# Scan phase: the GpSimd step that spreads C into the block-diagonal weights, with its constant tile and start-up semaphore counts

A Trainium2 kernel in raw Bass, reviewed for correctness before it was run.

## The reference

~~~python
import numpy as np
import jax
import jax.numpy as jnp
def _softmax(x, axis=-1):
    return jax.nn.softmax(x, axis=axis)
def _gelu(x):
    return jax.nn.gelu(x, approximate=True)
def _silu(x):
    return jax.nn.silu(x)
def _sigmoid(x):
    return jax.nn.sigmoid(x)
def _layernorm(x, axis=-1, eps=1e-05):
    m = jnp.mean(x, axis=axis, keepdims=True)
    v = jnp.var(x, axis=axis, keepdims=True)
    return (x - m) / jnp.sqrt(v + eps)
def _scatter_add(tgt, idx, src, axis=0):
    return tgt.at[idx].add(src)
def _segment_sum(src, seg, n):
    return jax.ops.segment_sum(src, seg, n)
kernel_name = 'mk_cond_seq_d1_seqx_r4_8a4a62'
def setup_inputs(seed: int=0):
    np.random.seed(seed)
    _w = jnp.asarray
    def _rec_inputs():
        import jax
        import jax.numpy as jnp
        _rk = jax.random.key(seed)
        x = -0.0002928 + 1 * jax.random.normal(jax.random.fold_in(_rk, 1), (16, 256, 256), jnp.float32)
        _lenS = 256 - jax.random.randint(jax.random.fold_in(_rk, 7), (16,), 0, max(1, 256 // 4) + 1, jnp.int32)
        _lenS2 = 256 - jax.random.randint(jax.random.fold_in(_rk, 8), (16,), 0, max(1, 256 // 4) + 1, jnp.int32)
        cond_1024 = 0.000887014 + 1.03683 * jax.random.normal(jax.random.fold_in(_rk, 11), (16, 256), jnp.float32)
        return (x, cond_1024)
    x, cond_1024 = _rec_inputs()
    def _L0_cond_setup():
        import jax, jax.numpy as jnp
        import numpy as np
        B, L, D_MODEL, COND = (2, 512, 256, 256)
        D_STATE, EXPAND = (64, 2)
        D_INNER = EXPAND * D_MODEL
        MLP_H = 2 * D_MODEL
        EPS = 1e-05
        def _adaln(x, c, w, b):
            mod = (c @ w + b)[:, None, :]
            shift, scale, gate = jnp.split(mod, 3, axis=-1)
            mu = jnp.mean(x, axis=-1, keepdims=True)
            var = jnp.var(x, axis=-1, keepdims=True)
            normed = (x - mu) * jax.lax.rsqrt(var + EPS) * (1.0 + scale) + shift
            return (normed, gate)
        def _ssm(h, in_w, xproj_w, dt_bias, A_log, Dskip, out_w):
            xz = h @ in_w
            xs, z = jnp.split(xz, 2, axis=-1)
            xs = jax.nn.silu(xs)
            proj = xs @ xproj_w
            dt = jax.nn.softplus(proj[..., :D_INNER] + dt_bias)
            Bm = proj[..., D_INNER:D_INNER + D_STATE]
            Cm = proj[..., D_INNER + D_STATE:]
            A = -jnp.exp(A_log)
            def step(hst, ins):
                dt_t, B_t, C_t, x_t = ins
                dA = jnp.exp(dt_t[:, :, None] * A)
                hst = hst * dA + (dt_t * x_t)[:, :, None] * B_t[:, None, :]
                y_t = jnp.einsum('bds,bs->bd', hst, C_t)
                return (hst, y_t)
            tm = lambda a: jnp.swapaxes(a, 0, 1)
            h0 = jnp.zeros((h.shape[0], D_INNER, D_STATE), h.dtype)
            _, ys = jax.lax.scan(step, h0, (tm(dt), tm(Bm), tm(Cm), tm(xs)))
            y = jnp.swapaxes(ys, 0, 1) + xs * Dskip
            return y * jax.nn.silu(z) @ out_w
        key = jax.random.key(seed)
        ks = jax.random.split(key, 24)
        p = lambda i, shape, s=0.02: jax.random.normal(ks[i], shape, jnp.float32) * s
        inp = {'x': jax.random.normal(ks[0], (B, L, D_MODEL), jnp.float32), 'c': jax.random.normal(ks[1], (B, COND), jnp.float32), 'adaln_mamba_w': p(2, (COND, 3 * D_MODEL)), 'adaln_mamba_b': jnp.zeros((3 * D_MODEL,), jnp.float32), 'adaln_mlp_w': p(3, (COND, 3 * D_MODEL)), 'adaln_mlp_b': jnp.zeros((3 * D_MODEL,), jnp.float32), 'mlp_w1': p(4, (D_MODEL, MLP_H)), 'mlp_w2': p(5, (D_MODEL, MLP_H)), 'mlp_w3': p(6, (MLP_H, D_MODEL))}
        a_init = jnp.log(jnp.tile(jnp.arange(1, D_STATE + 1, dtype=jnp.float32), (D_INNER, 1)))
        for j, pre in enumerate(['fwd', 'bwd']):
            o = 7 + 6 * j
            inp[f'{pre}_in_w'] = p(o, (D_MODEL, 2 * D_INNER))
            inp[f'{pre}_xproj_w'] = p(o + 1, (D_INNER, D_INNER + 2 * D_STATE))
            inp[f'{pre}_dt_bias'] = jnp.zeros((D_INNER,), jnp.float32)
            inp[f'{pre}_A_log'] = a_init
            inp[f'{pre}_D'] = jnp.ones((D_INNER,), jnp.float32)
            inp[f'{pre}_out_w'] = p(o + 2, (D_INNER, D_MODEL))
        return inp
    _L0_cond_all = _L0_cond_setup()
    _L0_cond_in = {k: v for k, v in _L0_cond_all.items() if k in ('adaln_mamba_w', 'adaln_mamba_b', 'adaln_mlp_w', 'adaln_mlp_b', 'mlp_w1', 'mlp_w2', 'mlp_w3', 'fwd_in_w', 'fwd_xproj_w', 'fwd_dt_bias', 'fwd_A_log', 'fwd_D', 'fwd_out_w', 'bwd_in_w', 'bwd_xproj_w', 'bwd_dt_bias', 'bwd_A_log', 'bwd_D', 'bwd_out_w')}
    del _L0_cond_all
    return {'x': x, 'cond_1024': cond_1024, 'L0_cond_adaln_mamba_w': _L0_cond_in['adaln_mamba_w'], 'L0_cond_adaln_mamba_b': _L0_cond_in['adaln_mamba_b'], 'L0_cond_adaln_mlp_w': _L0_cond_in['adaln_mlp_w'], 'L0_cond_adaln_mlp_b': _L0_cond_in['adaln_mlp_b'], 'L0_cond_mlp_w1': _L0_cond_in['mlp_w1'], 'L0_cond_mlp_w2': _L0_cond_in['mlp_w2'], 'L0_cond_mlp_w3': _L0_cond_in['mlp_w3'], 'L0_cond_fwd_in_w': _L0_cond_in['fwd_in_w'], 'L0_cond_fwd_xproj_w': _L0_cond_in['fwd_xproj_w'], 'L0_cond_fwd_dt_bias': _L0_cond_in['fwd_dt_bias'], 'L0_cond_fwd_A_log': _L0_cond_in['fwd_A_log'], 'L0_cond_fwd_D': _L0_cond_in['fwd_D'], 'L0_cond_fwd_out_w': _L0_cond_in['fwd_out_w'], 'L0_cond_bwd_in_w': _L0_cond_in['bwd_in_w'], 'L0_cond_bwd_xproj_w': _L0_cond_in['bwd_xproj_w'], 'L0_cond_bwd_dt_bias': _L0_cond_in['bwd_dt_bias'], 'L0_cond_bwd_A_log': _L0_cond_in['bwd_A_log'], 'L0_cond_bwd_D': _L0_cond_in['bwd_D'], 'L0_cond_bwd_out_w': _L0_cond_in['bwd_out_w']}
def reference(x, cond_1024, L0_cond_adaln_mamba_w, L0_cond_adaln_mamba_b, L0_cond_adaln_mlp_w, L0_cond_adaln_mlp_b, L0_cond_mlp_w1, L0_cond_mlp_w2, L0_cond_mlp_w3, L0_cond_fwd_in_w, L0_cond_fwd_xproj_w, L0_cond_fwd_dt_bias, L0_cond_fwd_A_log, L0_cond_fwd_D, L0_cond_fwd_out_w, L0_cond_bwd_in_w, L0_cond_bwd_xproj_w, L0_cond_bwd_dt_bias, L0_cond_bwd_A_log, L0_cond_bwd_D, L0_cond_bwd_out_w):
    import jax
    import jax.numpy as jnp
    def _L0_cond_ref(x, c, adaln_mamba_w, adaln_mamba_b, adaln_mlp_w, adaln_mlp_b, mlp_w1, mlp_w2, mlp_w3, fwd_in_w, fwd_xproj_w, fwd_dt_bias, fwd_A_log, fwd_D, fwd_out_w, bwd_in_w, bwd_xproj_w, bwd_dt_bias, bwd_A_log, bwd_D, bwd_out_w):
        import jax, jax.numpy as jnp
        import numpy as np
        B, L, D_MODEL, COND = (2, 512, 256, 256)
        D_STATE, EXPAND = (64, 2)
        D_INNER = EXPAND * D_MODEL
        MLP_H = 2 * D_MODEL
        EPS = 1e-05
        def _adaln(x, c, w, b):
            mod = (c @ w + b)[:, None, :]
            shift, scale, gate = jnp.split(mod, 3, axis=-1)
            mu = jnp.mean(x, axis=-1, keepdims=True)
            var = jnp.var(x, axis=-1, keepdims=True)
            normed = (x - mu) * jax.lax.rsqrt(var + EPS) * (1.0 + scale) + shift
            return (normed, gate)
        def _ssm(h, in_w, xproj_w, dt_bias, A_log, Dskip, out_w):
            xz = h @ in_w
            xs, z = jnp.split(xz, 2, axis=-1)
            xs = jax.nn.silu(xs)
            proj = xs @ xproj_w
            dt = jax.nn.softplus(proj[..., :D_INNER] + dt_bias)
            Bm = proj[..., D_INNER:D_INNER + D_STATE]
            Cm = proj[..., D_INNER + D_STATE:]
            A = -jnp.exp(A_log)
            def step(hst, ins):
                dt_t, B_t, C_t, x_t = ins
                dA = jnp.exp(dt_t[:, :, None] * A)
                hst = hst * dA + (dt_t * x_t)[:, :, None] * B_t[:, None, :]
                y_t = jnp.einsum('bds,bs->bd', hst, C_t)
                return (hst, y_t)
            tm = lambda a: jnp.swapaxes(a, 0, 1)
            h0 = jnp.zeros((h.shape[0], D_INNER, D_STATE), h.dtype)
            _, ys = jax.lax.scan(step, h0, (tm(dt), tm(Bm), tm(Cm), tm(xs)))
            y = jnp.swapaxes(ys, 0, 1) + xs * Dskip
            return y * jax.nn.silu(z) @ out_w
        h, gate = _adaln(x, c, adaln_mamba_w, adaln_mamba_b)
        h_fwd = _ssm(h, fwd_in_w, fwd_xproj_w, fwd_dt_bias, fwd_A_log, fwd_D, fwd_out_w)
        h_bwd = jnp.flip(_ssm(jnp.flip(h, 1), bwd_in_w, bwd_xproj_w, bwd_dt_bias, bwd_A_log, bwd_D, bwd_out_w), 1)
        x = x + gate * (h_fwd + h_bwd)
        h, gate = _adaln(x, c, adaln_mlp_w, adaln_mlp_b)
        mlp_out = jax.nn.silu(h @ mlp_w1) * (h @ mlp_w2) @ mlp_w3
        return x + gate * mlp_out
    x = _L0_cond_ref(x, cond_1024, L0_cond_adaln_mamba_w, L0_cond_adaln_mamba_b, L0_cond_adaln_mlp_w, L0_cond_adaln_mlp_b, L0_cond_mlp_w1, L0_cond_mlp_w2, L0_cond_mlp_w3, L0_cond_fwd_in_w, L0_cond_fwd_xproj_w, L0_cond_fwd_dt_bias, L0_cond_fwd_A_log, L0_cond_fwd_D, L0_cond_fwd_out_w, L0_cond_bwd_in_w, L0_cond_bwd_xproj_w, L0_cond_bwd_dt_bias, L0_cond_bwd_A_log, L0_cond_bwd_D, L0_cond_bwd_out_w)
    return x
_drawn_inputs = setup_inputs
def setup_inputs(seed=0):
    import zlib
    import numpy as np
    out = dict(_drawn_inputs(seed))
    spreads = {'L0_cond_adaln_mamba_b': (0.0, 0.1),
     'L0_cond_adaln_mlp_b': (0.0, 0.1),
     'L0_cond_fwd_dt_bias': (0.0, 0.1),
     'L0_cond_fwd_D': (1.0, 0.2),
     'L0_cond_bwd_dt_bias': (0.0, 0.1),
     'L0_cond_bwd_D': (1.0, 0.2)}
    factors = {}
    for name, (base, spread) in spreads.items():
        noise = np.random.default_rng([zlib.crc32(name.encode()), seed]).standard_normal(out[name].shape)
        drawn = base * np.exp(spread * noise) if base else spread * noise
        out[name] = jnp.asarray(drawn.astype(out[name].dtype))
    for name, factor in factors.items():
        out[name] = (out[name] * factor).astype(out[name].dtype)
    return out
~~~

## The kernel before

This version failed with a data race:

~~~text
RaceCondition: Serialization hazard (Pool instruction with Q7 core 4 reading SBUF partitions 64-79 then Pool instruction with Q7 core 0 reading SBUF partitions 64-79): the earlier instruction is Pool instruction #31 and engine Pool is only synchronized with Pool instructions through #25 when the current instruction issues; two Q7 cores both reading, or both writing, the same 16 SBUF partitions at the same time can corrupt data and hang the Pool engine (seen on trn2 hardware). Make the Pool engine wait for the earlier instruction's completion before it issues the current one.
Earlier instruction:
I-3029 :  PL TensorTensor wait:S[b_scanned]>=R[Pool_tmp_3013] out=[dt.float32@b_ud_set+1536:[[2048, 128], [1, 512]]] in=[dt.float32@b_ur_set+112:[[512, 128], [128, 2], [1, 16], [0, 16]], dt.float32@b_mask_set:[[16, 128], [0, 2], [0, 16], [1, 16]]] op=AluOpType.mult  update:S[b_ud_made]++1
Current instruction:
I-3037 :  PL TensorTensor out=[dt.float32@b_cw_set+131080:[[2048, 64], [256, 4], [33, 8]]] in=[dt.float32@b_cr_set+4096:[[64, 64], [1, 32]], dt.float32@b_ones_set+2048:[[32, 64], [1, 32]]] op=AluOpType.mult  update:S[b_cw_made]++1
~~~

Parts that the change does not touch are left out, as marked.

~~~python
import concourse.bass as bass
from concourse import mybir
from contextlib import ExitStack
fp32 = mybir.dt.float32
bf16 = mybir.dt.bfloat16
ALU = mybir.AluOpType
ACT = mybir.ActivationFunctionType
BATCH, SEQ, DM = 16, 256, 256
COND = 256
DI, DS = 512, 64
MLP = 512
EPS = 1e-5
P = 128
CB = 2
CH = BATCH // CB
T = CB * SEQ
TB = T // P
MB = DM // P
CK = COND // P
JB = DI // P
DIRS = 2
PASSES = DIRS * CH
TC = 32
NCH = SEQ // TC
TT = 16
NTB = TC // TT
RT = 4
SPN = P // TT
STEPS = RT // 2 * SPN
SD = 2 * TT
QT = 4
QG = TC // QT
JP = NCH * STEPS
PAIRS = JP // 2
PW = DI + 2 * DS
SHIFT1, SCALE1, GATE1, SHIFT2, SCALE2, GATE2 = (MB * k for k in range(6))
NMOD = 6 * MB
def hold(sp, count, sem, value):
    sp.wait_ge(sem, value)
    sp.sem_inc(count, 1)
def identity_matrix(pool, tile, made, n):
    pool.memset(tile, 1.0).then_inc(made, 1)
    pool.wait_ge(made, n + 1)
    pool.affine_select(out=tile, in_=tile, compare_op=ALU.is_equal, fill=0.0, base=0,
                       pattern=[[-1, P]], channel_multiplier=1).then_inc(made, 1)
def project_phase(nc, x, cond, w_mod, b_mod, w_in, w_xp, dt_bias, mod, scr):
    ctx = ExitStack()
    with ctx:
        def sb(name, shape, dt=fp32):
            return ctx.enter_context(nc.sbuf_tensor(name, shape, dt))
        def sem(name):
            return ctx.enter_context(nc.semaphore(name))
        ident = sb("a_ident", [P, P])
        win = sb("a_win", [P, DIRS, MB, 2 * DI])
        wxp = sb("a_wxp", [P, DIRS, JB, PW])
# ... lines 56 to 76 left out
        u = sb("a_u", [P, JB, T])
        bt = sb("a_bt", [P, CB, TB // CB, CB, DS])
        ct = sb("a_ct", [DS, T])
        uT = sb("a_uT", [P, TB, DI])
        bank = [ctx.enter_context(nc.psum_tensor(f"a_bank{n}", [P, T], fp32)) for n in range(8)]
        sp_passed = sem("a_sp_passed")
        made = sem("a_made")
        loaded = sem("a_loaded")
        w_loaded = sem("a_w_loaded")
# ... lines 86 to 102 left out
        XS, Z, DT, BJ, CJ, UT = (XS0, XS1), (Z0, Z1), (DT0, DT1), (B0, B1), (C0, C1), (UT0, UT1)
        EV = JOBS - XS0
        X_BANK = (UT0 + TB - MB) % 8
        MISSING = TB
# ... lines 107 to 117 left out
        with nc.Block() as block:
            @block.gpsimd
            def _(pool):
                identity_matrix(pool, ident[:], made, 0)
                pool.memset(bt[:, :, :, :, :], 0.0).then_inc(made, 1)
            @block.sync
            def _(sp):
# ... lines 125 to 142 left out
                def put(dst, src, what):
                    sp.dma_start(dst, src).then_inc(st[what], 16)
                def rows(scratch, c, d):
                    return scratch[bass.ds(c + d * CH, 1), :, :].rearrange("a (k p) n -> p (a k) n", p=P)
                def put_x(c, d, first):
                    hold(sp, sp_passed, evac, job_evac(c, XS[d] + JB - 1, first))
                    put(rows(scr["xs"], c, d), xs[:, d, :, :], "xs")
                    hold(sp, sp_passed, evac, job_evac(c, Z[d] + JB - 1, first))
                    put(rows(scr["sz"], c, d), sz[:, :, :], "sz")
                def put_dt(c, d):
                    hold(sp, sp_passed, evac, job_evac(c, CJ[d]))
                    put(rows(scr["b"], c, d), bt[:, :, :, :, :].rearrange("p b h e s -> p (b h) (e s)"), "bc")
                    put(scr["c"][bass.ds(c + d * CH, 1), :, :].rearrange("a s t -> s (a t)"), ct[:, :], "bc")
                    hold(sp, sp_passed, dt_done, c * DIRS + (d + 1))
                    put(rows(scr["dt"], c, d), dt[:, :, :], "dt")
                def put_ut(c, d, job):
                    hold(sp, sp_passed, evac, job)
                    put(rows(scr["ut"], c, d), uT[:, :, :], "ut")
                def body(c, first, last):
                    if not last:
# ... lines 163 to 177 left out
            def _(pe):
# ... lines 179 to 187 left out
                pe.wait_ge(mod_done, 1)
                pe.wait_ge(made, 2)
                def free(c, n, first):
                    if n in (X_BANK, X_BANK + 1):
# ... lines 192 to 213 left out
                def turn_x(c):
# ... lines 215 to 217 left out
                    for k in range(MB):
                        for t in range(TB):
                            turned = nc.tensor.transpose(bank[X_BANK + k][:, t * P:(t + 1) * P],
                                                         xn[:, t, k * P:(k + 1) * P], ident[:])
                        turned.then_inc(turned_x, 1)
                def dtbc(c, d, first, next_x=False):
# ... lines 224 to 228 left out
                    for t in range(TB):
                        for k in range(JB):
                            last = nc.tensor.matmul(bank[BJ[d] % 8][:, t * DS:(t + 1) * DS],
                                                    xs[:, d, k, t * P:(t + 1) * P], wxp[:, d, k, DI:DI + DS],
                                                    start=(k == 0), stop=(k == JB - 1))
                    last.then_inc(full, 1)
                    free(c, CJ[d], first)
                    for k in range(JB):
                        last = nc.tensor.matmul(bank[CJ[d] % 8][0:DS, :], wxp[:, d, k, DI + DS:PW],
                                                xs[:, d, k, :], start=(k == 0), stop=(k == JB - 1))
                    last.then_inc(full, 1)
                def turn_u(c, job, n_u):
                    pe.wait_ge(u_done, n_u)
                    for t in range(TB):
                        n = job + t
                        free(c, n, False)
                        for j in range(JB):
                            last = nc.tensor.transpose(bank[n % 8][:, j * P:(j + 1) * P],
                                                       u[:, j, t * P:(t + 1) * P], ident[:])
                        last.then_inc(full, 1)
                def body(c, first, last):
# ... lines 250 to 262 left out
            def _(act):
                act.sem_inc(evac, EV + MISSING)
                act.wait_ge(made, 3)
                act.wait_ge(w_loaded, 16 * 3 * DIRS)
                def root(c):
# ... lines 268 to 278 left out
                def dtbc_out(c, d, next_x=False):
# ... lines 280 to 289 left out
                    for b in range(CB):
                        half = TB // CB * DS
                        last = nc.scalar.activation(bt[:, b, :, b, :], bank[BJ[d] % 8][:, b * half:(b + 1) * half]
                                                    .rearrange("p (t s) -> p t s", s=DS), ACT.Copy)
                    last.then_inc(evac, 1)
                    act.wait_ge(full, job_full(c, CJ[d]))
                    nc.scalar.activation(ct[:, :], bank[CJ[d] % 8][0:DS, :], ACT.Copy).then_inc(evac, 1)
                def exp_ln(c, d):
                    act.wait_ge(evac, job_evac(c, DT[d] + JB - 1))
# ... lines 299 to 333 left out
            def _(dve):
                dve.sem_inc(xn_done, 1)
                dve.sem_inc(u_done, 1)
                LN_LINKS, SP_LINKS = 3, 2
# ... lines 338 to 340 left out
                def norm(c, n):
# ... lines 342 to 350 left out
                    link(last, n + 2)
                    link(nc.vector.tensor_scalar(veps[:, :], mv[:, :, 1], EPS, None, ALU.add), n + 3)
                    nc.vector.reciprocal(rvar[:, :], veps[:, :]).then_inc(rvar_done, 1)
                    if start:
                        dve.wait_ge(loaded, 16 * (CK + 4))
                        dve.wait_ge(mod_ps, 1)
                        for k in range(NMOD):
                            one = 1.0 if k in (SCALE1, SCALE1 + 1, SCALE2, SCALE2 + 1) else 0.0
                            last = nc.vector.tensor_scalar(mod[:, k, :], bank[7][:, k * BATCH:(k + 1) * BATCH],
                                                           bmod[:, k:k + 1], one, ALU.add, ALU.add)
                        last.then_inc(mod_done, 1)
                        dve.wait_ge(mod_done, 1)
                        nc.vector.tensor_copy(modc[:, :, :], mod[:, :, 0:CB])
                    dve.wait_ge(rstd_done, c + 1)
                    for t in range(TB):
                        last = nc.vector.tensor_scalar(xn[:, t, :], xt[:, t, :], mv[:, t, 0:1], rstd[:, t:t + 1],
                                                       ALU.subtract, ALU.mult)
                    last.then_inc(xn_done, 1)
                def softplus(c, d, n):
                    dve.wait_ge(expln, c * 4 + (2 * d + 1))
                    link(nc.vector.tensor_scalar(wy[:, :, :], ey[:, :, :], 1.0, None, ALU.add), n + 1)
                    nc.vector.scalar_tensor_tensor(out=nd[:, :, :], in0=wy[:, :, :], scalar=-1.0, in1=ey[:, :, :],
                                                   op0=ALU.add, op1=ALU.subtract)
                    dve.wait_ge(expln, c * 4 + (2 * d + 2))
                    link(nc.vector.scalar_tensor_tensor(out=ln[:, :, :], in0=pre[:, :, :], scalar=0.0, in1=ln[:, :, :],
                                                        op0=ALU.max, op1=ALU.add), n + 2)
                    dve.wait_ge(st["dt"], (c * DIRS + (d + 1)) * 16)
                    nc.vector.tensor_tensor(dt[:, :, :], ln[:, :, :], nd[:, :, :], ALU.subtract).then_inc(dt_done, 1)
                    dve.wait_ge(dt_done, c * DIRS + (d + 1))
                def body(c, first, last):
                    n = c * (LN_LINKS + 2 * SP_LINKS) + LN_LINKS
                    softplus(c, 0, n)
                    if not first:
                        dve.wait_ge(full, job_full(c, UT1 + TB - 1))
                    nc.vector.tensor_tensor(u[:, :, :], dt[:, :, :], xs[:, 0, :, :], ALU.mult).then_inc(u_done, 1)
                    n = n + SP_LINKS
                    if not last:
                        norm(c + 1, n)
                        n = n + LN_LINKS
                    softplus(c, 1, n)
                    dve.wait_ge(full, job_full(c, UT0 + TB - 1))
                    nc.vector.tensor_tensor(u[:, :, :], dt[:, :, :], xs[:, 1, :, :], ALU.mult).then_inc(u_done, 1)
                norm(0, 0)
                chunks(dve, body)
def scan_phase(nc, a_log, scr):
    ctx = ExitStack()
    with ctx:
        def sb(name, shape, dt=fp32):
            return ctx.enter_context(nc.sbuf_tensor(name, shape, dt))
        def pb(name, shape):
            return ctx.enter_context(nc.psum_tensor(name, shape, fp32))
        def sem(name):
            return ctx.enter_context(nc.semaphore(name))
        NDA, NPR, NM, NDT = 4, 4, 4, 3
        QR = P // RT
        COLS = SD * TC
        H = COLS // 2
        ident = sb("b_ident", [P, P])
        mask = sb("b_mask", [P, TT])
        ones = sb("b_ones", [P, QT, QG])
        bmask = sb("b_bmask", [P, CB])
        ac = sb("b_ac", [P, DIRS, SPN, DS])
        aw = sb("b_aw", [P, DIRS, SPN, CB, DS])
        bw = sb("b_bw", [P, 2, NTB, CB * DS])
        ur = sb("b_ur", [P, 2, NTB, P])
        dr = sb("b_dr", [P, 2, SPN, TC])
        cr = sb("b_cr", [P, 2, QT, QG])
        ud = sb("b_ud", [P, NPR, NTB, TT, TT])
        dd = sb("b_dd", [P, NPR, TT, TC])
        dA = sb("b_dA", [P, NDA, 2, TT, TC])
        e0 = sb("b_first", [P, NM, 2, TT])
        hin = sb("b_hin", [P, NM, 2, TT])
        hs = sb("b_hs", [P, 2, DI, TC])
        cw = sb("b_cw", [P, 2, QT, QG * QR])
        ysb = sb("b_ysb", [P, 2, DI])
        u = pb("b_u", [P, 2, 2, H])
        e = [pb(f"b_ex{n}", [P, H]) for n in range(NDT)]
        y = pb("b_y", [P, DI])
        sp_passed = sem("b_sp_passed")
        made = sem("b_made")
        masked = sem("b_masked")
        a_loaded = sem("b_a_loaded")
        a_exp = sem("b_a_exp")
        a_done = sem("b_a_done")
        cleared = sem("b_cleared")
        u_loaded = [sem(f"b_u_loaded{n}") for n in range(2)]
        b_loaded = [sem(f"b_b_loaded{n}") for n in range(2)]
        d_loaded = [sem(f"b_d_loaded{n}") for n in range(2)]
        c_loaded = [sem(f"b_c_loaded{n}") for n in range(2)]
        ud_made = sem("b_ud_made")
        dd_made = sem("b_dd_made")
        cw_made = sem("b_cw_made")
        u_done = [sem(f"b_u_done{n}") for n in range(RT)]
        e_done = [sem(f"b_e_done{n}") for n in range(RT)]
        exp_done = sem("b_exp_done")
        e0_done = sem("b_e0_done")
# ... lines 447 to 453 left out
        U_DMAS, B_DMAS, D_DMAS, C_DMAS = RT * NTB, RT * NTB, RT * CB, CB
        CSTEPS = JP - STEPS
# ... lines 456 to 475 left out
        with nc.Block() as block:
            @block.sync
            def _(sp):
                for r in range(RT):
                    blk = (r + RT // 2) % RT
                    for d in range(DIRS):
                        for b in range(CB):
                            sp.dma_start(ac[r * QR + b * TT:r * QR + (b + 1) * TT, d, :, :],
                                         a_log[d][blk * P:(blk + 1) * P, :].rearrange("(v e) s -> e v s", e=TT)
                                         ).then_inc(a_loaded, 16)
                def load(p, c, first):
# ... lines 487 to 489 left out
                    if not (first and c < 2):
                        hold(sp, sp_passed, ud_made, p * PAIRS + ((c - 2) * (STEPS // 2) + STEPS // 2 + DIAG0))
                    rows = one("ut").rearrange("a (b q v t) (r d) -> r q v (a b) t d", b=CB, q=NCH, v=NTB, r=RT)
                    for r in range(RT):
                        for v in range(NTB):
                            sp.dma_start(ur[r * QR:(r + 1) * QR, n, v, :], rows[r][c][v]).then_inc(u_loaded[n], 16)
                    if not (first and c < 2):
                        hold(sp, sp_passed, dd_made, p * PAIRS + ((c - 2) * (STEPS // 2) + STEPS // 2 + DIAG0))
                    for r in range(RT):
                        blk = (r + RT // 2) % RT
                        rows = one("dt").rearrange("a (k v e) (b t) -> k b (a e) v t", k=JB, v=SPN, b=CB)[blk]
                        for b in range(CB):
                            sp.dma_start(dr[r * QR + b * TT:r * QR + (b + 1) * TT, n, :, :],
                                         rows[b][:, :, c * TC:(c + 1) * TC]).then_inc(d_loaded[n], 16)
                    if not (first and c < 2):
                        hold(sp, sp_passed, scanned, scanned_to(p, (c - 1) * STEPS - 1))
                    rows = one("b").rearrange("a (b q v t) s -> q v (a b) t s", b=CB, q=NCH, v=NTB)
                    for r in range(RT):
                        for v in range(NTB):
                            sp.dma_start(bw[r * QR:(r + 1) * QR, n, v, :], rows[c][v]).then_inc(b_loaded[n], 16)
                    if not (first and c < 2):
                        hold(sp, sp_passed, cw_made, p * (NCH * CB) + ((c - 1) * CB + CW0))
                    rows = one("c").rearrange("a s (b t) -> b (a s) t", b=CB)
                    for b in range(CB):
                        sp.dma_start(cr[b * DS:(b + 1) * DS, n, :, :].rearrange("p q g -> p (q g)"),
                                     rows[b][:, c * TC:(c + 1) * TC]).then_inc(c_loaded[n], 16)
                def store(p, c):
                    hold(sp, sp_passed, y_read, p * NCH + (c + 1 + Y0))
                    sp.dma_start(scr["y"][bass.ds(p * NCH + c, 1), :, :].rearrange("a p n -> p (a n)"),
                                 ysb[:, c % 2, :]).then_inc(y_stored, 16)
                for c in range(NCH):
                    if c >= 2:
                        store(0, c - 2)
                    load(0, c, True)
                with sp.Fori(1, PASSES) as p:
                    for c in range(NCH):
                        store(p, c - 2)
                        load(p, c, False)
                for c in range(NCH - 2, NCH + 1):
                    store(PASSES - 1, c)
                sp.wait_ge(y_stored, 16 * (PASSES * NCH + 1) + STORE0)
            @block.gpsimd
            def _(pool):
                identity_matrix(pool, ident[:], made, 0)
                for n in range(2):
                    pool.memset(cw[:, n, :, :], 0.0).then_inc(made, 1)
                pool.sem_inc(ud_made, DIAG0)
                pool.sem_inc(dd_made, DIAG0)
                pool.sem_inc(cw_made, CW0)
                pool.sem_inc(hin_made, CARRY0)
                pool.memset(ones[:, :, :], 1.0).then_inc(made, 1)
                pool.wait_ge(made, 5)
                pool.wait_ge(masked, 2)
                def turn_dt(p, i):
                    c, v = divmod(i, STEPS // 2)
                    if v == 0:
                        pool.wait_ge(d_loaded[c % 2], loaded_to(p, c, D_DMAS))
                    pool.wait_ge(scanned, scanned_to(p, 2 * (i - NPR) + 1))
                    nc.gpsimd.tensor_tensor(dd[:, i % NPR, :, :], dr[:, c % 2, v:v + 1, :].broadcast_to((P, TT, TC)),
                                            mask[:, :].unsqueeze(2).broadcast_to((P, TT, TC)), ALU.mult).then_inc(dd_made, 1)
                def turn_u(p, i):
                    c, v = divmod(i, STEPS // 2)
                    if v == 0:
                        pool.wait_ge(u_loaded[c % 2], loaded_to(p, c, U_DMAS))
                    pool.wait_ge(scanned, scanned_to(p, 2 * (i - NPR) + 1))
                    shape = (P, NTB, TT, TT)
                    nc.gpsimd.tensor_tensor(ud[:, i % NPR, :, :, :],
                                            ur[:, c % 2, :, v * TT:(v + 1) * TT].unsqueeze(3).broadcast_to(shape),
                                            mask[:, :].unsqueeze(1).unsqueeze(1).broadcast_to(shape), ALU.mult).then_inc(ud_made, 1)
                def spread_c(p, c):
                    n = c % 2
                    pool.wait_ge(c_loaded[n], loaded_to(p, c, C_DMAS))
                    pool.wait_ge(summed, p * (NCH * QT) + (c * QT + SUM0))
                    for b in range(CB):
                        rows = slice(b * DS, (b + 1) * DS)
                        first = b * QG
                        last = first + (QG - 1) * (QR + 1) + 1
                        nc.gpsimd.tensor_tensor(cw[rows, n, :, first:last:QR + 1], cr[rows, n, :, :], ones[rows, :, :],
                                                ALU.mult).then_inc(cw_made, 1)
                def carry_in(p, j):
                    c, k, kp, v = place(j)
                    pool.wait_ge(e0_done, p * (2 * CSTEPS) + 2 * (j - STEPS + 1))
                    pool.wait_ge(scanned, scanned_to(p, j - STEPS))
                    pool.wait_ge(carried, carried_to(p, j - NM))
                    nc.gpsimd.tensor_tensor(hin[:, j % NM, :, :].rearrange("p h d -> p (h d)"),
                                            e0[:, j % NM, :, :].rearrange("p h d -> p (h d)"),
                                            hs[:, (c - 1) % 2, k * SD:(k + 1) * SD, TC - 1], ALU.mult).then_inc(hin_made, 1)
                def ahead(p, i, turn, last):
                    if i < PAIRS:
                        turn(p, i)
                    elif not last:
                        turn(p + 1, i - PAIRS)
                def one_pass(p, last):
                    for i in range(PAIRS):
                        ahead(p, i + 2, turn_dt, last)
                        ahead(p, i + 1, turn_u, last)
                        if i % (STEPS // 2) == STEPS // 2 - 2:
                            spread_c(p, i // (STEPS // 2))
                        if i >= STEPS // 2:
                            carry_in(p, 2 * i)
                            carry_in(p, 2 * i + 1)
                turn_dt(0, 0)
                turn_dt(0, 1)
                turn_u(0, 0)
                with pool.Fori(0, PASSES - 1) as p:
                    one_pass(p, False)
                one_pass(PASSES - 1, True)
            @block.scalar
            def _(act):
                act.sem_inc(exp_done, EXP0)
                act.sem_inc(y_read, Y0)
                act.sem_inc(y_stored, STORE0)
                act.wait_ge(a_loaded, 16 * RT * DIRS * CB)
                nc.scalar.activation(ac[:, :, :, :], ac[:, :, :, :], ACT.Exp).then_inc(a_exp, 1)
                act.wait_ge(cleared, 1)
                def decay(p, j):
                    c, k, kp, v = place(j)
                    act.wait_ge(scanned, scanned_to(p, j - NDA))
                    if c:
                        act.wait_ge(hin_made, hin_to(p, j - NM))
                    for h in range(2):
                        unit = 2 * j + h
                        src = e[bank_of(unit)][:, :].rearrange("p (d t) -> p d t", t=TC)
                        act.wait_ge(e_done[2 * (1 - kp) + h], p * (JP // 2) + (j // 2 + 1))
                        if c:
                            nc.scalar.activation(e0[:, j % NM, h, :], src[:, :, 0], ACT.Exp).then_inc(e0_done, 1)
                        nc.scalar.activation(dA[:, j % NDA, h, :, 1:TC], src[:, :, 1:TC], ACT.Exp).then_inc(exp_done, 1)
                def read_y(p, c):
                    act.wait_ge(summed, p * (NCH * QT) + (c * QT + QT + SUM0))
                    act.wait_ge(y_stored, p * (NCH * 16) + (c * 16 - 16 + STORE0))
                    nc.scalar.activation(ysb[:, c % 2, :].rearrange("p (k v d) -> p v k d", k=RT, v=SPN),
                                         y[:, :].rearrange("p (v k d) -> p v k d", k=RT, v=SPN), ACT.Copy).then_inc(y_read, 1)
                def one_pass(p):
                    for j in range(JP):
                        decay(p, j)
                        if j % STEPS == STEPS - 3:
                            read_y(p, j // STEPS)
                with act.Fori(0, PASSES) as p:
                    one_pass(p)
                read_y(PASSES - 1, NCH)
            @block.vector
            def _(dve):
                dve.sem_inc(scanned, SCAN0)
                nc.vector.memset(dA[:, :, :, :, 0:1], 0.0).then_inc(cleared, 1)
                nc.vector.memset(hs[:, 1, :, :], 0.0).then_inc(cleared, 1)
                nc.vector.memset(aw[:, :, :, :, :], 0.0).then_inc(cleared, 1)
                dve.wait_ge(made, 2)
                same = ident[:, :].rearrange("p (m e) -> p e m", e=TT)
                nc.vector.tensor_reduce(mask[:, :], same, mybir.AxisListType.X, ALU.add).then_inc(masked, 1)
                same = ident[:, :].rearrange("p (g b e) -> p b g e", b=CB, e=TT)
                nc.vector.tensor_reduce(bmask[:, :], same, mybir.AxisListType.XY, ALU.add).then_inc(masked, 1)
                dve.wait_ge(masked, 2)
                dve.wait_ge(cleared, 3)
                dve.wait_ge(a_exp, 1)
                for b in range(CB):
                    nc.vector.tensor_scalar(aw[:, :, :, b, :], ac[:, :, :, :], bmask[:, b:b + 1], -1.0,
                                            ALU.mult, ALU.mult).then_inc(a_done, 1)
                def scan(p, j):
                    c, k, kp, v = place(j)
                    if k == 0:
                        dve.wait_ge(summed, p * (NCH * QT) + (c * QT + SUM0))
                    dve.wait_ge(exp_done, exped_to(p, 2 * j + 1))
                    for h in range(2):
                        dve.wait_ge(u_done[2 * kp + h], p * (JP // 2) + (j // 2 + 1))
                    if c:
                        dve.wait_ge(carried, carried_to(p, j))
                    nc.vector.tensor_tensor_scan(hs[:, c % 2, k * SD:(k + 1) * SD, :].rearrange("p d t -> p (d t)"),
                                                 dA[:, j % NDA, :, :, :].rearrange("p h d t -> p (h d t)"),
                                                 u[:, j % 2, :, :].rearrange("p h n -> p (h n)"), 0.0,
                                                 ALU.mult, ALU.add).then_inc(scanned, 1)
                with dve.Fori(0, PASSES) as p:
                    for j in range(JP):
                        scan(p, j)
            @block.tensor
            def _(pe):
                pe.sem_inc(carried, CARRY0)
                pe.sem_inc(summed, SUM0)
                pe.wait_ge(made, 4)
                pe.wait_ge(a_done, CB)
                def row(r):
                    return slice(r * QR, (r + 1) * QR)
                def inject(p, j, h, tb):
                    c, k, kp, v = place(j)
                    r = 2 * kp + h
                    dst = u[:, j % 2, h, :].rearrange("p (d w t) -> p d w t", w=NTB, t=TT)
                    ins = nc.tensor.matmul(dst[:, :, tb, :], bw[row(r), c % 2, tb, :], ud[row(r), j // 2 % NPR, tb, :, :],
                                           start=(tb == 0), stop=(tb == NTB - 1), tile_position=(r * QR, 0),
                                           skip_group_check=True)
                    if tb == NTB - 1:
                        ins.then_inc(u_done[r], 1)
                def exponent(p, d, j, h):
# ... lines 681 to 684 left out
                    nc.tensor.matmul(e[bank_of(unit)][:, :], aw[row(r), d, v, :, :].rearrange("p b s -> p (b s)"),
                                     dd[row(r), j // 2 % NPR, :, :].rearrange("p d t -> p (d t)"),
                                     start=True, stop=True, tile_position=(r * QR, 0), skip_group_check=True
                                     ).then_inc(e_done[r], 1)
                def exponents_at(p, d, j):
# ... lines 690 to 692 left out
                def carry(p, j):
                    pe.wait_ge(hin_made, hin_to(p, j))
                    for h in range(2):
                        ins = nc.tensor.matmul(u[:, j % 2, h, 0:H:TC], ident[:, :], hin[:, j % NM, h, :],
                                               start=False, stop=True, skip_group_check=True)
                    ins.then_inc(carried, 1)
                def add_up(p, c, g):
                    n = (c - 1) % 2
                    if g == 0:
                        pe.wait_ge(cw_made, p * (NCH * CB) + (c * CB + CW0))
                        pe.wait_ge(scanned, scanned_to(p, c * STEPS - 1))
                        pe.wait_ge(y_read, p * NCH + (c + Y0))
                    for q in range(QT):
                        ins = nc.tensor.matmul(y[q * QR:(q + 1) * QR, :], cw[:, n, q, g * QR:(g + 1) * QR],
                                               hs[:, n, :, q * QG + g], start=(g == 0), stop=(g == QG - 1),
                                               tile_position=(0, q * QR), skip_group_check=True)
                        if g == QG - 1:
                            ins.then_inc(summed, 1)
                def step(p, d, j, nxt):
# ... lines 712 to 724 left out
                    if c:
                        carry(p, j)
                    if 2 <= k < 2 + QG:
                        add_up(p, c, k - 2)
                def one_pass(p, d, nxt):
# ... lines 730 to 738 left out
                one_pass(PASSES - 1, 1, None)
                for g in range(QG):
                    add_up(PASSES - 1, NCH, g)
def output_phase(nc, x, w_out, w1, w2, w3, d_skip, mod, scr, out):
    ctx = ExitStack()
    with ctx:
        def sb(name, shape, dt=fp32):
            return ctx.enter_context(nc.sbuf_tensor(name, shape, dt))
        def sem(name):
            return ctx.enter_context(nc.semaphore(name))
        ident = sb("c_ident", [P, P])
        mean_w = sb("c_mean_w", [P, P])
        wo = sb("c_wo", [P, DIRS, JB, DM])
# ... lines 752 to 775 left out
        bank = [ctx.enter_context(nc.psum_tensor(f"c_bank{n}", [P, T], fp32)) for n in range(8)]
        OF, OB, XT, MEAN, VAR, FRONT_JOBS = 0, 2, 4, 6, 7, 8
        UP, DOWN, OUT, BACK_JOBS = 0, 8, 10, 12
        front_bank = (0, 1, 2, 3, 4, 5, 6, 7)
        Y_BANK = 4
        back_bank = (6, 7, 0, 1, 2, 3, 4, 5, 0, 1, 4, 5)
        sp_passed = sem("c_sp_passed")
        made = sem("c_made")
        wo_loaded = sem("c_wo_loaded")
        mlp_loaded = sem("c_mlp_loaded")
# ... lines 786 to 807 left out
        NY = DIRS * JB
        Y_ORDER = [((1 - d) * JB + k, d, k) for d in (1, 0) for k in range(JB)]
        Y_DMAS = TB + 2
# ... lines 811 to 814 left out
        with nc.Block() as block:
            @block.gpsimd
            def _(pool):
                identity_matrix(pool, ident[:], made, 0)
                pool.memset(mean_w[:], 1.0 / DM).then_inc(made, 1)
                with pool.Fori(0, CH) as f:
                    for n, d, k in Y_ORDER:
                        pool.wait_ge(gs_done, f * NY + n + 1)
                        nc.gpsimd.tensor_tensor(gs[:, d, k, :], gs[:, d, k, :], sz[:, d, k, :], ALU.mult).then_inc(gated, 1)
            @block.sync
            def _(sp):
                def load_y(f, d):
                    for n in range(TB):
                        b, h = divmod(n, TB // CB)
                        rows = scr["y"][bass.ds((f + d * CH) * NCH + (1 + h * (NCH // 2)), NCH // 2), :, :]
                        sp.dma_start(yt[:, d, n, :], rows.rearrange("c (q e) n -> (c q) e n", q=QT)[:, b * QG:(b + 1) * QG, :]
                                     ).then_inc(y_loaded[d], 16)
                    for dst, src in ((xs, scr["xs"]), (sz, scr["sz"])):
# ... lines 833 to 854 left out
            def _(pe):
                def turn_y(f):
                    if not isinstance(f, int):
                        pe.wait_ge(copied, f * 2 + (1 - 2))
                    for n, d, k in Y_ORDER:
# ... lines 860 to 863 left out
                        for t in range(TB):
                            last = nc.tensor.transpose(bank[Y_BANK + n % 2][:, t * P:(t + 1) * P],
                                                       yt[:, d, t, k * P:(k + 1) * P], ident[:])
                        last.then_inc(turned, 1)
                def front_products(f):
# ... lines 869 to 878 left out
                    for m in range(MB):
                        for t in range(TB):
                            last = nc.tensor.transpose(bank[front_bank[XT + m]][:, t * P:(t + 1) * P],
                                                       xt[:, t, m * P:(m + 1) * P], ident[:])
                        last.then_inc(front_full, 1)
                def over_channels(src, n):
# ... lines 885 to 894 left out
                def down_and_out(b):
# ... lines 896 to 902 left out
                    for t in range(TB):
                        for m in range(MB):
                            last = nc.tensor.transpose(
                                bank[back_bank[OUT + t // 2]][:, (t % 2 * MB + m) * P:(t % 2 * MB + m + 1) * P],
                                x2[:, m, t * P:(t + 1) * P], ident[:])
                        if t % 2:
                            last.then_inc(back_full, 1)
                pe.wait_ge(made, 3)
                pe.wait_ge(wo_loaded, 16 * DIRS)
                turn_y(0)
# ... lines 913 to 989 left out
            def _(dve):
                LINKS = 3
# ... lines 992 to 998 left out
                def skip_term(f):
                    for n, d, k in Y_ORDER:
# ... lines 1001 to 1005 left out
                        nc.vector.scalar_tensor_tensor(out=gs[:, d, k, :], in0=xs[:, d, k, :], scalar=dskip[:, d, k:k + 1],
                                                       in1=bank[Y_BANK + n % 2][:, :], op0=ALU.mult, op1=ALU.add
                                                       ).then_inc(gs_done, 1)
                def first_residual(f):
# ... lines 1010 to 1048 left out
                def gated_up(b, j):
                    dve.wait_ge(silu_done, b * JB + (j + 1))
                    dve.wait_ge(back_full, back_job(b, UP + 2 * j + 1))
                    nc.vector.tensor_tensor(gate[:, j, :], gate[:, j, :], bank[back_bank[UP + 2 * j + 1]][:, :],
                                            ALU.mult).then_inc(gate_done, 1)
                def second_residual(c):
                    dve.wait_ge(x1_kept, c + 1)
# ... lines 1056 to 1083 left out
def build(nc, a, out):
    scr = {k: nc.dram_tensor("scratch_" + k, [PASSES, DI, T], fp32).ap() for k in ("xs", "sz", "dt")}
    scr["ut"] = nc.dram_tensor("scratch_ut", [PASSES, T, DI], fp32).ap()
    scr["y"] = nc.dram_tensor("scratch_y", [1 + PASSES * NCH, P, DI], fp32).ap()
    scr["b"] = nc.dram_tensor("scratch_b", [PASSES, T, CB * DS], fp32).ap()
    scr["c"] = nc.dram_tensor("scratch_c", [PASSES, DS, T], fp32).ap()
    both = lambda name: [a[f"L0_cond_{d}_{name}"] for d in ("fwd", "bwd")]
    with nc.sbuf_tensor("mod", [P, NMOD, BATCH], fp32) as mod:
# ... lines 1092 to 1097 left out
def kernel(**inputs):
# ... lines 1099 to 1104 left out
    for name, value in inputs.items():
        v = _np.ascontiguousarray(value)
        arrays[f"in_{name}"] = v
        args[name] = nc.dram_tensor(f"in_{name}", v.shape, _mybir.dt.from_np(v.dtype), kind="ExternalInput").ap()
    out = nc.dram_tensor("out", (BATCH, SEQ, DM), fp32, kind="ExternalOutput").ap()
# ... lines 1110 to 1113 left out
~~~

## The change

The scan phase expands each chunk of C into `cw`, where each of the two batches owns its own columns and only its own 64 partitions are nonzero. The GpSimd multiply now runs over all 128 partitions for both batches and selects the half with a 0/1 tile, `hmask`, in place of a multiply by ones on a 64-partition slice. VectorE builds `hmask` from the identity matrix beside `mask` and `bmask`, and the waits on `made` and `masked` follow the new counts. Every Pool instruction then covers the same partitions, so each Q7 core always works on its own 16.

~~~diff
--- before.py
+++ after.py
@@ -406,9 +406,9 @@
         COLS = SD * TC
         H = COLS // 2
         ident = sb("b_ident", [P, P])
         mask = sb("b_mask", [P, TT])
-        ones = sb("b_ones", [P, QT, QG])
+        hmask = sb("b_hmask", [P, CB])
         bmask = sb("b_bmask", [P, CB])
         ac = sb("b_ac", [P, DIRS, SPN, DS])
         aw = sb("b_aw", [P, DIRS, SPN, CB, DS])
         bw = sb("b_bw", [P, 2, NTB, CB * DS])
@@ -536,11 +536,10 @@
                 pool.sem_inc(ud_made, DIAG0)
                 pool.sem_inc(dd_made, DIAG0)
                 pool.sem_inc(cw_made, CW0)
                 pool.sem_inc(hin_made, CARRY0)
-                pool.memset(ones[:, :, :], 1.0).then_inc(made, 1)
-                pool.wait_ge(made, 5)
-                pool.wait_ge(masked, 2)
+                pool.wait_ge(made, 4)
+                pool.wait_ge(masked, 3)
                 def turn_dt(p, i):
                     c, v = divmod(i, STEPS // 2)
                     if v == 0:
                         pool.wait_ge(d_loaded[c % 2], loaded_to(p, c, D_DMAS))
@@ -560,13 +559,12 @@
                     n = c % 2
                     pool.wait_ge(c_loaded[n], loaded_to(p, c, C_DMAS))
                     pool.wait_ge(summed, p * (NCH * QT) + (c * QT + SUM0))
                     for b in range(CB):
-                        rows = slice(b * DS, (b + 1) * DS)
                         first = b * QG
                         last = first + (QG - 1) * (QR + 1) + 1
-                        nc.gpsimd.tensor_tensor(cw[rows, n, :, first:last:QR + 1], cr[rows, n, :, :], ones[rows, :, :],
-                                                ALU.mult).then_inc(cw_made, 1)
+                        nc.gpsimd.tensor_tensor(cw[:, n, :, first:last:QR + 1], cr[:, n, :, :],
+                                                hmask[:, b:b + 1].unsqueeze(2).broadcast_to((P, QT, QG)), ALU.mult).then_inc(cw_made, 1)
                 def carry_in(p, j):
                     c, k, kp, v = place(j)
                     pool.wait_ge(e0_done, p * (2 * CSTEPS) + 2 * (j - STEPS + 1))
                     pool.wait_ge(scanned, scanned_to(p, j - STEPS))
@@ -637,9 +635,11 @@
                 same = ident[:, :].rearrange("p (m e) -> p e m", e=TT)
                 nc.vector.tensor_reduce(mask[:, :], same, mybir.AxisListType.X, ALU.add).then_inc(masked, 1)
                 same = ident[:, :].rearrange("p (g b e) -> p b g e", b=CB, e=TT)
                 nc.vector.tensor_reduce(bmask[:, :], same, mybir.AxisListType.XY, ALU.add).then_inc(masked, 1)
-                dve.wait_ge(masked, 2)
+                same = ident[:, :].rearrange("p (b s) -> p b s", b=CB)
+                nc.vector.tensor_reduce(hmask[:, :], same, mybir.AxisListType.X, ALU.add).then_inc(masked, 1)
+                dve.wait_ge(masked, 3)
                 dve.wait_ge(cleared, 3)
                 dve.wait_ge(a_exp, 1)
                 for b in range(CB):
                     nc.vector.tensor_scalar(aw[:, :, :, b, :], ac[:, :, :, :], bmask[:, b:b + 1], -1.0,
~~~

## The check

The check is the build for the chip, then a run in the instruction-level simulator with its race detector on. The run must end, and the outputs must be finite and agree with the reference within bounds. The ways it can end:

A. it passes
B. a data race: two accesses to the same memory (SBUF, PSUM or DRAM) that nothing orders, a PSUM bank conflict among them
C. a semaphore race: a wait that different increments can meet, or an increment or clear that is not ordered with a wait and can change what the wait sees
D. deadlock or hang: instructions wait on each other for ever, whether the build finds the cycle, the simulator stops, or the run times out
E. NaN or inf turns up in an output or on the way
F. wrong values: finite, but they differ from the reference by more than the check allows
G. a read of memory that was never written or still holds another tile's data, or an access out of bounds
H. the build refuses the kernel: no space, an operand or instruction that the hardware rules do not allow, or a check of the builder such as low-precision accumulation
I. the chip stops the program with an error

## The review, before the run

**The reported hazard.** The message names core 4 reading partitions 64-79 in a 128-partition `ud` multiply, then core 0 reading the same partitions in a multiply that starts at partition 64. So the cores are counted from the start of the instruction. The new call uses `cw[:, n, ...]`, `cr[:, n, :, :]` and `hmask[:, b:b + 1]`, all 128 partitions. The other visible Pool instructions are also full height: `identity_matrix`, both `cw` memsets, `dd`, `ud`, `hin`, the `bt` memset, the `mean_w` memset and the `gs` gating. With core k always on 16k..16k+15, no pair of them can repeat the hazard.

**Values of `hmask`.** `ident` viewed as `p (b s) -> p b s` with b=2 and summed over s (64) gives 1 exactly where p // 64 == b. `cr[b * DS:(b + 1) * DS]` is loaded by batch halves, so this is the right selector. `bmask`, which follows (p // 16) % 2, would have been the wrong one.

**Columns of `cw`.** QR=32 and QG=8. For b=0 the slice is 0:232:33, and for b=1 it is 8:240:33, inside 256. Each has 8 elements. 33g never equals 8+33g', so the b=1 write does not erase the b=0 write. Rows of the other half now receive cr*0, where they previously kept the memset zero. The other half of `cr` is loaded and finite: `spread_c` waits for `loaded_to(p, c, C_DMAS)` with C_DMAS = 2, both half DMAs. `add_up` therefore sees the same weights as before.

**Start-up counts.**
- `made`: two increments from `identity_matrix` and two from the `cw` memsets make 4. Pool and PE wait for 4, and VectorE for 2. The fifth increment left with `ones`, and no visible wait needs it.
- `masked`: three VectorE reductions, and both `pool.wait_ge(masked, 3)` and `dve.wait_ge(masked, 3)` match. VectorE needs only `made` 2 before them, and Pool reaches that before its own wait, so there is no cycle.
- `hmask` is written once before that wait and only read afterwards.

**Reuse of `cr` and `cw`.**
- `cw_made` still rises by 2 per chunk, 16 per pass. PE waits for `p * (NCH * CB) + (c * CB + CW0)`, which covers chunk c-1.
- SP reloads `cr[c % 2]` after `(c - 1) * CB`, which covers both reads of chunk c-2.
- Pool rewrites `cw[n]` after `c * QT` in `summed`. That is the end of `add_up(p, c - 1)`, the last reader of chunk c-2.

**Deadlock.** `spread_c` keeps its place at i % 8 == 6. Its waits concern chunk c's load and `add_up(p, c - 1)`, which PE issues in steps 2 to 9 of chunk c-1. Neither depends on the later `carry_in` of this Pool trip.

**Shapes and build.** `[P,1]` unsqueezed to `[P,1,1]` and broadcast to (128, 4, 8) is the pattern that `mask` and `dr` already use. `cw`, `cr` and `hmask` are fp32 SBUF tensors. `hmask` is smaller than `ones`, so space is no concern.

**Rest of the scan, by layout.** The block-diagonal `bw`, the `dd` and `ud` diagonals, the (v r d) order of `hs` undone in `read_y`, and the 129 stored `y` rows are consistent. The scan resets at each channel through `dA[..., 0] = 0`, and the carry enters through `u[:, j % 2, h, 0:H:TC]`. The arithmetic is fp32, and the softplus carries a correction term.

**Least trust.** The previous run stopped at the first `spread_c`, in chunk 0. Carries, later `add_up` calls, pass changes and the whole output phase were not reached in that run. Parts of PE's `step`, `place`, the offsets such as SUM0 and the backward time flip are not shown. A second, unrelated fault could sit there, although every visible count closes.

Chances: A 82%, B 6%, C 1%, D 3%, E 0.5%, F 4%, G 1%, H 2%, I 0.5%.

Forecast: A

## The result

The version failed with a semaphore race.

~~~text
SemaphoreRace: Activation (I-6859) waits for semaphore $156 b_y_stored >= 2064, which can be met by SP (I-2944) (incremented it to 2064) and also by SP (I-2947) (incremented it to 2080): on hardware the wait may pass after either.
~~~

## The repair

A later version passed the same check. Against the failing version:

~~~diff
--- before.py
+++ after.py
@@ -443,20 +443,20 @@
         u_done = [sem(f"b_u_done{n}") for n in range(RT)]
         e_done = [sem(f"b_e_done{n}") for n in range(RT)]
         exp_done = sem("b_exp_done")
         e0_done = sem("b_e0_done")
         hin_made = sem("b_hin_made")
         carried = sem("b_carried")
         scanned = sem("b_scanned")
         summed = sem("b_summed")
         y_read = sem("b_y_read")
-        y_stored = sem("b_y_stored")
-        SCAN0, EXP0, DIAG0, CW0, SUM0, Y0, STORE0, CARRY0 = 32, 4, 16, 4, 4, 1, 32, 4
+        y_stored = [sem(f"b_y_stored{n}") for n in range(2)]
+        SCAN0, EXP0, DIAG0, CW0, SUM0, Y0, STORE0, CARRY0 = 32, 4, 16, 4, 4, 1, 16, 4
         U_DMAS, B_DMAS, D_DMAS, C_DMAS = RT * NTB, RT * NTB, RT * CB, CB
         CSTEPS = JP - STEPS
         def scanned_to(p, j):
             return p * JP + (j + 1 + SCAN0)
         def exped_to(p, unit):
             return p * (2 * JP) + (unit + 1 + EXP0)
         def carried_to(p, j):
             return p * CSTEPS + (j - STEPS + 1 + CARRY0)
         def hin_to(p, j):
@@ -510,30 +510,31 @@
                     if not (first and c < 2):
                         hold(sp, sp_passed, cw_made, p * (NCH * CB) + ((c - 1) * CB + CW0))
                     rows = one("c").rearrange("a s (b t) -> b (a s) t", b=CB)
                     for b in range(CB):
                         sp.dma_start(cr[b * DS:(b + 1) * DS, n, :, :].rearrange("p q g -> p (q g)"),
                                      rows[b][:, c * TC:(c + 1) * TC]).then_inc(c_loaded[n], 16)
                 def store(p, c):
                     hold(sp, sp_passed, y_read, p * NCH + (c + 1 + Y0))
                     sp.dma_start(scr["y"][bass.ds(p * NCH + c, 1), :, :].rearrange("a p n -> p (a n)"),
-                                 ysb[:, c % 2, :]).then_inc(y_stored, 16)
+                                 ysb[:, c % 2, :]).then_inc(y_stored[c % 2], 16)
                 for c in range(NCH):
                     if c >= 2:
                         store(0, c - 2)
                     load(0, c, True)
                 with sp.Fori(1, PASSES) as p:
                     for c in range(NCH):
                         store(p, c - 2)
                         load(p, c, False)
                 for c in range(NCH - 2, NCH + 1):
                     store(PASSES - 1, c)
-                sp.wait_ge(y_stored, 16 * (PASSES * NCH + 1) + STORE0)
+                for n in range(2):
+                    sp.wait_ge(y_stored[n], 16 * (PASSES * NCH // 2 + 1 - n) + STORE0)
             @block.gpsimd
             def _(pool):
                 identity_matrix(pool, ident[:], made, 0)
                 for n in range(2):
                     pool.memset(cw[:, n, :, :], 0.0).then_inc(made, 1)
                 pool.sem_inc(ud_made, DIAG0)
                 pool.sem_inc(dd_made, DIAG0)
                 pool.sem_inc(cw_made, CW0)
                 pool.sem_inc(hin_made, CARRY0)
@@ -590,37 +591,38 @@
                 turn_dt(0, 1)
                 turn_u(0, 0)
                 with pool.Fori(0, PASSES - 1) as p:
                     one_pass(p, False)
                 one_pass(PASSES - 1, True)
             @block.scalar
             def _(act):
                 act.sem_inc(exp_done, EXP0)
                 act.sem_inc(y_read, Y0)
-                act.sem_inc(y_stored, STORE0)
+                for n in range(2):
+                    act.sem_inc(y_stored[n], STORE0)
                 act.wait_ge(a_loaded, 16 * RT * DIRS * CB)
                 nc.scalar.activation(ac[:, :, :, :], ac[:, :, :, :], ACT.Exp).then_inc(a_exp, 1)
                 act.wait_ge(cleared, 1)
                 def decay(p, j):
                     c, k, kp, v = place(j)
                     act.wait_ge(scanned, scanned_to(p, j - NDA))
                     if c:
                         act.wait_ge(hin_made, hin_to(p, j - NM))
                     for h in range(2):
                         unit = 2 * j + h
                         src = e[bank_of(unit)][:, :].rearrange("p (d t) -> p d t", t=TC)
                         act.wait_ge(e_done[2 * (1 - kp) + h], p * (JP // 2) + (j // 2 + 1))
                         if c:
                             nc.scalar.activation(e0[:, j % NM, h, :], src[:, :, 0], ACT.Exp).then_inc(e0_done, 1)
                         nc.scalar.activation(dA[:, j % NDA, h, :, 1:TC], src[:, :, 1:TC], ACT.Exp).then_inc(exp_done, 1)
                 def read_y(p, c):
                     act.wait_ge(summed, p * (NCH * QT) + (c * QT + QT + SUM0))
-                    act.wait_ge(y_stored, p * (NCH * 16) + (c * 16 - 16 + STORE0))
+                    act.wait_ge(y_stored[c % 2], p * (NCH // 2 * 16) + (c // 2 * 16 + STORE0))
                     nc.scalar.activation(ysb[:, c % 2, :].rearrange("p (k v d) -> p v k d", k=RT, v=SPN),
                                          y[:, :].rearrange("p (v k d) -> p v k d", k=RT, v=SPN), ACT.Copy).then_inc(y_read, 1)
                 def one_pass(p):
                     for j in range(JP):
                         decay(p, j)
                         if j % STEPS == STEPS - 3:
                             read_y(p, j // STEPS)
                 with act.Fori(0, PASSES) as p:
                     one_pass(p)
~~~

## Why

**The lines.** Every store of `ysb` ends in `ysb[:, c % 2, :]).then_inc(y_stored, 16)`. Two buffers take turns, but both count on one semaphore. ScalarE guards the reuse of a buffer with `act.wait_ge(y_stored, p * (NCH * 16) + (c * 16 - 16 + STORE0))`.

**The arithmetic.** PASSES is 16 and NCH is 8. The repair's removed line gives STORE0 = 32. Number the rows m = 8p + c, from 0 to 128. When stores up to row m have finished, `y_stored` is 32 + 16(m + 1). `read_y` for row m waits for 16m + 16, which is the value after row m - 2, the last store of the same buffer.

The value 2064 gives m = 128. That is the last call, `read_y(PASSES - 1, NCH)`, which writes buffer 0 and needs row 126, `store(15, 6)`. Stores up to row 126 give 32 + 16 * 127 = 2064, and row 127 brings 2080. Those are the two values in the message. The distance I-2944 to I-2947 fits one `hold` (a wait and an increment) and one DMA.

**The order that is missing.**
- `store(p, c)` waits only for `y_read`. Row 127 is issued once `read_y` of row 127 is done.
- That read waited for row 125, not row 126. SP never waits for `y_stored` between stores.
- Rows 126 and 127 can therefore be in flight together, from buffers 0 and 1, both adding to one semaphore that stood at 2048. The wait for 2064 can pass on a mixture of increments from both rows while row 126 still reads buffer 0. ScalarE then overwrites that buffer.

**Where the fault came from.** The change under review touches none of these lines. The earlier version already had the shared semaphore, but its run stopped at a Pool hazard. The `hmask` change was followed by a run that got as far as the end of the scan phase.

**The repair.** `y_stored` becomes two semaphores. Stores use `y_stored[c % 2]`, the wait becomes `y_stored[c % 2], p * (NCH // 2 * 16) + (c // 2 * 16 + STORE0)`, and STORE0 drops to 16.
- For the final read the value is 960 + 64 + 16 = 1040. The even rows 0 to 126 are 64 stores, and 16 + 64 * 16 = 1040.
- The next increment on that semaphore is row 128, which is held on `y_read` until this very read is done.
- In general, store m is issued only after `read_y(m)`, which waited for store m - 2. Each semaphore has at most one store in flight.
- The final waits also close: 65 even stores give 1056 and 64 odd stores give 1040, as `16 * (PASSES * NCH // 2 + 1 - n) + STORE0` asks.

This is a cure, since one increment alone can now meet each wait on a store. All lines of the repair serve it: the list, the offset, the seeding loop, the store, the read and the final waits. The later version passed the check.

**What is not settled.** SP does not wait for `y_stored` between neighbouring rows in the loops either, yet the tool reported only the last wait. One visible difference is that rows 126 and 127 are the first stores in SP's order with no `load` between them. The last read also follows the one before it more closely. Which of these made the detector object there, and by what rule, no run shows.

## On a chip

Yes, it could do harm: the Trainium skill's page "DMA: Bandwidth & Descriptors" says that a DMA's engines raise the semaphore separately, and that two DMAs in flight on one semaphore can let a wait pass before the earlier one has landed. Here ScalarE could overwrite buffer 0 while row 126 is still being read from it, and the stored `y` row could then be wrong. By the code, row 127's store is issued only after the next chunk's `read_y`, so row 126 would have to be slow for the two to overlap; no chip run is shown.

## The review in hindsight

The forecast of A was wrong, and C had 1%. The review followed the changed lines and the buffers beside them, `cr` and `cw`, correctly. It never traced `ysb` or `y_stored`. It took "the 129 stored `y` rows are consistent" as enough and closed with "although every visible count closes". That assumed that a count which reaches its value proves which DMA brought it there.

The visible lines showed otherwise. `.then_inc(y_stored, 16)` serves both `ysb[:, c % 2, :]` buffers. `read_y` asks only for the store two rows back, and `store` holds only on `y_read`, so two stores may be open at once. This holds whatever the value of STORE0, which is not printed there. The same phase already splits `u_loaded`, `b_loaded`, `d_loaded` and `c_loaded` into two semaphores each, and the single `y_stored` is the exception among the DMA semaphores of buffers that take turns.

The review was right that the previous run had stopped early and that "A second, unrelated fault could sit there". That remark called for a walk over the remaining semaphores, above all those raised by DMAs.

## What to carry to other kernels

For each semaphore that DMAs raise, ask how many of its DMAs can be in flight at the moment of each wait; a total that adds up does not name the DMA that finished. With buffers that take turns, give each buffer its own semaphore, as the Trainium skill's page "DMA: Bandwidth & Descriptors" advises. When a change repairs an early failure, code that the failed run never reached is still untested, so review its semaphores too, in lines that the change does not touch.
